# A change to a kernel

A Trainium2 kernel in raw Bass for eight cores. Each change is traced through the code before it is run; then its result is given, and at the end why.

## The inputs

The reference program's inputs, by name, type and shape, before any split over the cores:

~~~text
L0_attn_x: float32 [32, 512, 256]
L0_attn_ln_w: float32 [256]
L0_attn_ln_b: float32 [256]
L0_attn_w_xproj: float32 [256, 192]
L0_attn_w_dt: float32 [64, 256]
L0_attn_b_dt: float32 [256]
L0_attn_A_log: float32 [256, 64]
L0_attn_Dp: float32 [256]
L0_attn_w_out: float32 [256, 256]
L0_ffn_Win: float32 [256, 64]
L0_ffn_bin_: float32 [64]
L0_ffn_W1: float32 [64, 16]
L0_ffn_b1: float32 [64, 16]
L0_ffn_W2: float32 [64, 16]
L0_ffn_b2: float32 [64]
L0_ffn_Wout: float32 [64, 256]
L0_ffn_bout: float32 [256]
~~~

## The kernel

This version passes the check below. Parts that the changes do not touch are left out, as marked.

~~~python
import concourse.bass as bass
from concourse import mybir
from contextlib import ExitStack
F32 = mybir.dt.float32
BF16 = mybir.dt.bfloat16
ALU = mybir.AluOpType
ACT = mybir.ActivationFunctionType
AX = mybir.AxisListType
class Signal:
    def __init__(self, handle, per_tile, tiles):
        self.handle, self.per_tile, self.tiles = handle, per_tile, tiles
class Step:
    setup = None
    def __init__(self, r):
        self.r = r
    def of(self, signal, tile, count=None):
        per = signal.per_tile
        value = min(per * (self.r + tile) + (per if count is None else count), per * signal.tiles)
        return (signal.handle, value) if value > 0 else (self.setup.handle, 1)
def build(nc, x, per_row, x_proj, dt_proj, out_proj, bout, out, NS, M, INNER):
    TOKENS, D = x.shape
    P = 128
    H2 = D // P
    RANK = dt_proj.shape[0] - 1
    SEQ = 512
    TILES = TOKENS // P
    TC = 64
    CHUNKS = TOKENS // TC
    SEQ_TILES = SEQ // P
    G = 4
    QD = P // G
    QT = TC // G
    PARTS = 3 * H2
    TERMS = 3 * PARTS
    W = TC + 1
    UNITS = 8
    UC = P // UNITS
    NK = INNER // 2
    EPS = 1e-5
    WEIGHT_LOADS = 2
    LOAD_FIRST_DX = 4
    LEAD, LAG = 3, 2
    RING = 5
    C_RING = 4
    FIRST_STATS_X, STATS_X, NORM_X, TURN_X, SCALE_X = 0, (5, 6, 7), 2, 7, 8
    REST_U = 1
    PROJECT, B_REST, B_MIDDLE, B_LAST, SUM_DT, TAKE_T = 13, 13, 15, 15, 15, 15
    EXP_T, SUM_U, LN_U, RECIP_U, TURN_DX_FIRST, TURN_DX = 0, 1, 2, 3, 4, 9
    DX_REST, DELTA_FIRST = 9, 8
    FIRST_INPUTS = (15,15,15,15,15,15,15,15)
    Y_TURN, PLACE_C = 2, 4
    MIX, ADD_X = (13, 14), (13, 14, 15)
    LAST_Y_PARTS, LAST_Y_SUM = 2, (8, 11)
    LAST_Y, LAST_MIX, LAST_TILE = 4, 6, {7: (0, 1), 8: (2, 3), 10: (4, 5)}
    TURN_X1, COPY_X1, SUM_S, HIDDEN = 4, 4, 5, (5, 6, 7, 8)
    SUM_G, BIAS_G, SUM_F, ADD_X1 = (9, 10), 10, 12, 11
    assert H2 * NS == P and RANK + NS == P and H2 * M == P and UC * TC == 1024
    ctx = ExitStack()
    with ctx:
        def sb(name, shape, dt=F32):
            return ctx.enter_context(nc.sbuf_tensor(name, shape, dt))
        def sig(name, per_tile=1):
            return Signal(ctx.enter_context(nc.semaphore(name)), per_tile, TILES)
        delta_dram = nc.dram_tensor("delta_parts", (TILES, PARTS, P * P), BF16, kind="Internal").ap()
        dx_dram = nc.dram_tensor("dx_parts", (TILES, PARTS, P * P), BF16, kind="Internal").ap()
        b_dram = nc.dram_tensor("b_parts", (TILES, PARTS, P * P), BF16, kind="Internal").ap()
        a_dram = nc.dram_tensor("a_parts", (1, PARTS, P * P), BF16, kind="Internal").ap()
        state = sb("state", [P, 2, P, W])
        decay = sb("decay", [P, 4, UC, W])
        a_rows = sb("a_rows", [P, QD, P], BF16)
        b_rows = sb("b_rows", [P, 2, QT, P], BF16)
        delta_rows = sb("delta_rows", [P, 2, G, QD // 2, TC], BF16)
        dx_rows = sb("dx_rows", [P, 2, G, QT, P], BF16)
        c_cols = sb("c_cols", [P, 2, TC, 32])
        x_in = sb("x_in", [P, D])
        x_ln = sb("x_ln", [P, D])
        root_diag = sb("root_diag", [P, P])
        xn_t = sb("xn_t", [P, 2, H2, P])
        xd_t = sb("xd_t", [P, RING, H2, P])
        sp_t = sb("sp_t", [P, H2, P])
        sp_ln = sb("sp_ln", [P, H2, P])
        sp_e = sb("sp_e", [P, H2, P])
        sp_u = sb("sp_u", [P, H2, P])
        sp_c = sb("sp_c", [P, H2, P])
        sp_r = sb("sp_r", [P, H2, P])
        delta_parts = sb("delta_parts_sb", [P, 3, H2, P], BF16)
        dx_parts = sb("dx_parts_sb", [P, H2, 3, P], BF16)
        b_parts = sb("b_parts_sb", [P, 3, H2, P], BF16)
        dx_tok = sb("dx_tok", [P, H2, P])
        b_tok = sb("b_tok", [P, NS])
        c_t = sb("c_t", [P, C_RING, P])
        dtr_t = sb("dtr_t", [RANK + 1, P])
        y_tok = sb("y_tok", [P, P])
        z_t = sb("z_t", [P, H2, P])
        x_res = sb("x_res", [P, D])
        x1 = sb("x1", [P, D])
        x1_ln = sb("x1_ln", [P, D])
        x1_t = x1_ln[:, :].rearrange("p (h t) -> p h t", h=H2)
        hidden = sb("hidden", [P, NK, P])
        g_t = sb("g_t", [P, P])
        a_parts = hidden[:, 0:3, :].rearrange("p n t -> p (n t)").bitcast(BF16)\
                                   .rearrange("p (a h c) -> p a h c", a=3, h=H2)
        a_exp = hidden[:, 3, :].rearrange("p (h n) -> p h n", h=H2)
        y_out = sb("y_out", [P, D])
        stats = sb("stats", [P, 3, 6])
        moments = sb("moments", [P, 3, 2])
        rstd = sb("rstd", [P, 3, 2])
        wdt_sb = sb("wdt_sb", [RANK + 1, D])
        bout_sb = sb("bout_sb", [P, D])
        ident = sb("ident", [P, P])
        w2_diag = sb("w2_diag", [P, NK, M])
        g_bias = sb("g_bias", [P, 1])
        hidden_bias = sb("hidden_bias", [P, NK])
        def parts_of(packed, shapes):
            views, at = [], 0
            for a, b in shapes:
                views.append(packed[:, at:at + a * b].rearrange("p (a b) -> p a b", a=a))
                at += a * b
            assert at == packed.shape[1]
            return views
# ... lines 121 to 123 left out
        x_proj_sb = sb("x_proj_sb", list(x_proj.shape))
        wx_sb, = parts_of(x_proj_sb, ((H2, RANK + 2 * NS),))
        out_proj_sb = sb("out_proj_sb", list(out_proj.shape))
        wout_sb, win_sb, fout_sb = parts_of(out_proj_sb, ((H2, D), (H2, P), (1, D)))
        x_rec = sb("x_rec", [P, 1])
        minus_half = sb("minus_half", [P, 2])
        def ps(name, shape):
            return ctx.enter_context(nc.psum_tensor(name, shape, F32))
# ... lines 132 to 134 left out
        tr_ps = ps("tr_ps", [P, 512])
        proj_ps = ps("proj_ps", [P, 512])
        post_ps = ps("post_ps", [P, 512])
        (per_row_loaded, weights_loaded, ident_zeroed, ident_made, rows_zeroed, a_rows_zeroed, c_zeroed,
         setup_dve, setup_act, setup_done, a_split, a_written, a_loaded, ffn_setup, ffn_biased, diag_made,
         ffn_ready, late_weights) = (
            sig(name, 0) for name in (
                "per_row_loaded", "weights_loaded", "ident_zeroed", "ident_made", "rows_zeroed", "a_rows_zeroed",
                "c_zeroed", "setup_dve", "setup_act", "setup_done", "a_split", "a_written", "a_loaded", "ffn_setup",
                "ffn_biased", "diag_made", "ffn_ready", "late_weights"))
        exponent_filled = sig("exponent_filled", 16)
        decay_made = sig("decay_made", 16)
        input_filled = sig("input_filled", 16)
        input_placed = sig("input_placed", 16)
        first_placed = [sig(f"first_placed{p}", 0) for p in range(2)]
        scanned = sig("scanned", 16)
        carried = sig("carried", 4)
        c_placed = sig("c_placed", 4)
        y_summed = sig("y_summed", 2)
        y_copied = sig("y_copied", 2)
        y_turned = sig("y_turned", 2)
        z_made = sig("z_made", 2)
        b_written = sig("b_written", 64)
        delta_written = sig("delta_written", 32)
        dx_written = sig("dx_written", 64)
        delta_loaded = [sig(f"delta_loaded{h}", 128) for h in range(2)]
        rows_loaded = [sig(f"rows_loaded{k}", 128) for k in range(2)]
        x_loaded = sig("x_loaded", 16)
        stats_made = sig("stats_made", 5)
        rstd_made = sig("rstd_made")
        normed = sig("normed")
        root_placed = sig("root_placed")
        x_turned = sig("x_turned")
        x_scaled = sig("x_scaled", 4)
        projected = sig("projected")
        proj_copied = sig("proj_copied", 2)
        dt_summed = sig("dt_summed")
        t_taken = sig("t_taken", 2)
        e_made = sig("e_made")
        u_made = sig("u_made")
        ln_made = sig("ln_made")
        r_made = sig("r_made")
        softplus_steps = sig("softplus_steps", 5)
        delta_cast = sig("delta_cast")
        delta_rest = sig("delta_rest", 3)
        dx_turned = sig("dx_turned")
        dx_cast = sig("dx_cast")
        dx_rest = sig("dx_rest")
        dx_last = sig("dx_last", 2)
        b_cast = sig("b_cast", 2)
        b_rest = sig("b_rest")
        b_last = sig("b_last")
        res_loaded = sig("res_loaded", 16)
        mixed = sig("mixed")
        x1_steps = sig("x1_steps", 4)
        x1_normed = sig("x1_normed", 2)
        x1_biased = sig("x1_biased")
        x1_turned = sig("x1_turned")
        x1_copied = sig("x1_copied")
        s_summed = sig("s_summed")
        hidden_made = sig("hidden_made", NK)
        g_summed = sig("g_summed")
        g_made = sig("g_made")
        f_summed = sig("f_summed")
        out_made = sig("out_made")
        out_stored = sig("out_stored", 16)
        def is_tile(j):
            return 0 <= j < TILES
        def is_chunk(c):
            return 0 <= c < CHUNKS
        def slot_before(st, k, s):
            if s > 0:
                return st, k, s - 1
            return (st, 0, UNITS - 1) if k else (Step(st.r - 1), 1, UNITS - 1)
        def first_chunk(st, k):
            return 2 * st.r + k + 1 == 0
        def first_input_ps(s):
            return exponent_ps if s % 2 == 0 else input_ps
        def last_chunk(st, k):
            return 2 * st.r + k == CHUNKS - 1
        def exponent_of(st, k, s):
            return input_ps if last_chunk(st, k) and s % 2 else exponent_ps
        def first_units(st, slot):
            return [u for u in range(UNITS) if st.r == -1 and FIRST_INPUTS[u] == slot]
        def y_slot(st, k, after):
            return UNITS * k + after if st.r < TILES or k == 0 else LAST_Y + after // 2
        def mix_slot(st, h):
            return MIX[h] if st.r < TILES else LAST_MIX
        def post_of(st, tile):
            return post_ps if st.r + tile < TILES - 1 else input_ps[:, 512:]
        def x1_of(st, tile):
            return x1 if st.r + tile < TILES - 1 else x_in
        def run_finish(finish, st, slot):
            if st.r > TILES and slot in sum(LAST_TILE.values(), ()):
                return
            finish(st, slot)
            for s in LAST_TILE.get(slot, ()) if st.r == TILES else ():
                finish(Step(TILES + 1), s)
        def run_steps(step):
            for i in range(-LEAD, TILES + LAG):
                step(Step(i))
        def every_part_thrice(dram):
            return dram.unsqueeze(1).broadcast_to([PARTS, 3, dram.shape[1]])
        def all_parts_thrice(dram):
            return dram.unsqueeze(0).broadcast_to([3, PARTS, dram.shape[1]])
        def token_group(dram, g):
            return dram[:, g * 2 * QT * P:(g + 1) * 2 * QT * P].rearrange("r (q c) -> q r c", c=P)
        def normalise(eng, st, n, src, dst, signal, tile):
            eng.wait_ge(*st.of(signal, tile, 1))
            eng.tensor_scalar(dst[:, :], src[:, :], moments[:, n, 0:1], rstd[:, n, 1:2],
                              ALU.subtract, ALU.mult).then_inc(signal.handle, 1)
        OLD = LEAD - 1
        def softplus_rest_of_u(dve, st):
            dve.wait_ge(*st.of(u_made, OLD))
            dve.wait_ge(*st.of(softplus_steps, OLD - 1, 4))
            dve.scalar_tensor_tensor(sp_c[:, :, :], sp_u[:, :, :], -1.0, sp_e[:, :, :], ALU.add, ALU.subtract)\
               .then_inc(softplus_steps.handle, 1)
        def softplus_sum(eng, st):
            eng.wait_ge(*st.of(r_made, OLD))
            eng.wait_ge(*st.of(softplus_steps, OLD, 1))
            eng.tensor_tensor(sp_c[:, :, :], sp_c[:, :, :], sp_r[:, :, :], ALU.mult).then_inc(softplus_steps.handle, 1)
            eng.wait_ge(*st.of(softplus_steps, OLD, 2))
            eng.tensor_tensor(sp_c[:, :, :], sp_ln[:, :, :], sp_c[:, :, :], ALU.subtract)\
               .then_inc(softplus_steps.handle, 1)
            eng.wait_ge(*st.of(softplus_steps, OLD, 3))
            eng.tensor_tensor(sp_t[:, :, :], sp_t[:, :, :], sp_c[:, :, :], ALU.add).then_inc(softplus_steps.handle, 1)
            eng.wait_ge(*st.of(softplus_steps, OLD, 4))
            eng.tensor_tensor(sp_e[:, :, :], sp_t[:, :, :], xn_t[:, (st.r + OLD) % 2, :, :], ALU.mult)\
               .then_inc(softplus_steps.handle, 1)
        def rest_of_delta(eng, st):
            eng.wait_ge(*st.of(delta_cast, OLD))
            eng.wait_ge(*st.of(softplus_steps, OLD))
            eng.tensor_tensor(sp_t[:, :, :], sp_t[:, :, :], delta_parts[:, 0, :, :], ALU.subtract)\
               .then_inc(delta_rest.handle, 1)
            eng.wait_ge(*st.of(delta_rest, OLD, 1))
            eng.tensor_copy(delta_parts[:, 1, :, :], sp_t[:, :, :]).then_inc(delta_rest.handle, 1)
            eng.wait_ge(*st.of(delta_rest, OLD, 2))
            eng.tensor_tensor(delta_parts[:, 2, :, :], sp_t[:, :, :], delta_parts[:, 1, :, :], ALU.subtract)\
               .then_inc(delta_rest.handle, 1)
        def rest_of_dx(eng, st):
            eng.wait_ge(*st.of(dx_rest, OLD))
            eng.tensor_copy(dx_parts[:, :, 1, :], dx_tok[:, :, :]).then_inc(dx_last.handle, 1)
            eng.wait_ge(*st.of(dx_last, OLD, 1))
            eng.tensor_tensor(dx_parts[:, :, 2, :], dx_tok[:, :, :], dx_parts[:, :, 1, :], ALU.subtract)\
               .then_inc(dx_last.handle, 1)
        def first_of_all(st):
            return st.r + OLD == 0
        def dx_slot(st):
            return TURN_DX_FIRST if first_of_all(st) else TURN_DX
        def dx_in_psum():
            return proj_ps[:, 0:D].rearrange("p (h g q) -> p h q g", h=H2, g=G)
        def by_row_groups(tokens):
            return tokens.rearrange("p h (q g) -> p h q g", g=G)
        def b_in_psum():
            return proj_ps[:, P:P + NS]
        def both_blocks(a):
            return b_parts[:, a, :, :].rearrange("p h (b c) -> p (h b) c", c=NS)[:, 0:2 * H2:3, :]
        def load_dx(queue, st, k):
            if not is_chunk(2 * st.r + 2 + k):
                return
            queue.wait_ge(*st.of(dx_written, 1))
            queue.wait_ge(*st.of(input_filled, 0, 8 * k + 8))
            for g in range(G):
                lo = (2 * g + k) * QT * P
                queue.dma_start(dx_rows[32 * g:32 * g + TERMS, k, g, :, :].rearrange("p q c -> p (q c)"),
                             all_parts_thrice(dx_dram[st.r + 1, :, lo:lo + QT * P])
                             ).then_inc(rows_loaded[k].handle, 16)
        def write_dx(queue, st):
            queue.wait_ge(*st.of(dx_last, 2))
            for g in range(G):
                queue.dma_start(token_group(dx_dram[st.r + 2], g),
                             dx_parts[g:P:G, :, :, :].rearrange("p h a c -> p (h a) c")
                             ).then_inc(dx_written.handle, 16)
# ... lines 308 to 310 left out
        def _(sp):
# ... lines 312 to 314 left out
            def write_a():
                sp.wait_ge(a_split.handle, 1)
                for h in range(H2):
                    sp.dma_start(a_dram[:, 3 * h:3 * h + 3, :].rearrange("o a (p c) -> p (o a) c", c=P),
                                 a_parts[:, :, h, :]).then_inc(a_written.handle, 16)
            def load_a():
                sp.wait_ge(a_written.handle, 16 * H2)
                sp.wait_ge(a_rows_zeroed.handle, 1)
                for g in range(G):
                    sp.dma_start(a_rows[32 * g:32 * g + TERMS, :, :].rearrange("p q c -> p (q c)"),
                                 all_parts_thrice(a_dram[0, :, g * QD * P:(g + 1) * QD * P])
                                 ).then_inc(a_loaded.handle, 16)
            def load_delta(st, k, half):
                if not is_chunk(2 * st.r + k):
                    return
                sp.wait_ge(*st.of(exponent_filled, 0, 8 * (k - 1) + 4 * (half + 1)))
                for g in range(G):
                    lo = k * P * TC + (g * QD + half * (QD // 2)) * TC
                    sp.dma_start(delta_rows[32 * g:32 * g + TERMS, half, g, :, :].rearrange("p q t -> p (q t)"),
                                 every_part_thrice(delta_dram[st.r, :, lo:lo + QD // 2 * TC])
                                 ).then_inc(delta_loaded[half].handle, 16)
            def load_b(st, k):
                if not is_chunk(2 * st.r + 2 + k):
                    return
                sp.wait_ge(*st.of(b_written, 1))
                sp.wait_ge(*st.of(input_filled, 0, 8 * k + 8))
                for g in range(G):
                    lo = (2 * g + k) * QT * P
                    sp.dma_start(b_rows[32 * g:32 * g + TERMS, k, :, :].rearrange("p q c -> p (q c)"),
                                 every_part_thrice(b_dram[st.r + 1, :, lo:lo + QT * P])
                                 ).then_inc(rows_loaded[k].handle, 16)
            def write_b(st):
                sp.wait_ge(*st.of(b_last, 2))
                for g in range(G):
                    sp.dma_start(token_group(b_dram[st.r + 2], g),
                                 b_parts[g:P:G, :, :, :].rearrange("p a h c -> p (a h) c")
                                 ).then_inc(b_written.handle, 16)
            def write_delta(st):
                sp.wait_ge(*st.of(delta_rest, 2))
                for k in range(2):
                    sp.dma_start(
                        delta_dram[st.r + 2, :, k * P * TC:(k + 1) * P * TC].rearrange("r (p t) -> p r t", t=TC),
                        delta_parts[:, :, :, k * TC:(k + 1) * TC].rearrange("p a h t -> p (a h) t")
                    ).then_inc(delta_written.handle, 16)
            def load_x(tile):
                sp.dma_start(x_in[:, :], x[tile * P:(tile + 1) * P, :]).then_inc(x_loaded.handle, 16)
            def next_x(st):
                sp.wait_ge(*st.of(normed, LEAD))
                load_x(st.r + LEAD + 1)
# ... lines 364 to 406 left out
            first_steps()
            for i in range(TILES + LAG):
                step(Step(i))
            for written in (out_stored, b_written, delta_written, dx_written):
                sp.wait_ge(written.handle, written.per_tile * TILES)
        @block.tensor
        def _(pe):
            mm = pe.matmul
            pe.wait_ge(setup_done.handle, 1)
            def exponent(st, k, s):
                pe.wait_ge(*st.of(decay_made, 0, 8 * k + s - (1 if last_chunk(st, k) and s > 0 else 0)))
                if last_chunk(st, k) and s == 1:
                    pe.wait_ge(*st.of(input_placed, 0, UNITS))
                if st.r == 0 and k == 0 and s == 0:
                    pe.wait_ge(first_placed[0].handle, UNITS // 2)
                if s % 4 == 0:
                    pe.wait_ge(*st.of(delta_loaded[s // 4], 0, 64 * (k + 1)))
                for q in range(4 * s, 4 * s + 4):
                    last = mm(exponent_of(st, k, s)[:, (q % 4) * G * TC:(q % 4 + 1) * G * TC], a_rows[:, q, :],
                              delta_rows[:, s // 4, :, q % (QD // 2), :], start=True, stop=True)
                last.then_inc(exponent_filled.handle, 1)
            def scan_input(st, k, s):
# ... lines 429 to 439 left out
                for n in range(2):
                    q = 2 * s + n
                    last = mm(filled[:, n * 512:(n + 1) * 512], b_rows[:, kn, q, :],
                              dx_rows[:, kn, :, q, :], start=True, stop=True)
                last.then_inc(input_filled.handle, 1)
            def last_y_sum(st, part):
# ... lines 446 to 450 left out
                for q in range(QT):
                    for g in range(G):
                        t = QT * g + q
                        last = mm(input_ps[32 * g:32 * g + 32, ch], c_cols[:, 1, t, :], state[:, 1, ch, 1 + G * q + g],
                                  start=(q == 0), stop=(q == QT - 1))
                if part == LAST_Y_PARTS - 1:
                    last.then_inc(y_summed.handle, 1)
            def turn_y(st, k):
                pe.wait_ge(*st.of(y_copied, 0, k - 1))
                if k == 0:
                    pe.wait_ge(*st.of(t_taken, LEAD - 1))
                else:
                    pe.wait_ge(*st.of(x_scaled, LEAD))
                pe.transpose(tr_ps[:, 0:P], y_tok[:, :], ident[:, :]).then_inc(y_turned.handle, 1)
            def y_sum(st, k, s):
# ... lines 466 to 470 left out
                for n in range(2):
                    for g in range(G):
                        t = QT * g + 2 * s + n
                        last = mm(y_ps[32 * g:32 * g + 32, 0:P], c_cols[:, kp, t, :], state[:, kp, :, 1 + G * (2 * s + n) + g],
                                  start=(s == 0 and n == 0), stop=(s == UNITS - 1 and n == 1))
                if s == UNITS - 1:
                    last.then_inc(y_summed.handle, 1)
            def step(st):
# ... lines 479 to 481 left out
                if r == 1:
                    pe.wait_ge(late_weights.handle, 16 * WEIGHT_LOADS)
                if r == LAG:
                    pe.wait_ge(ffn_ready.handle, 1)
                for k in range(2):
# ... lines 487 to 504 left out
            def prepare(st, slot):
                r = st.r
                if slot == TURN_X and is_tile(r + LEAD):
# ... lines 508 to 513 left out
                    for h in range(H2):
                        last = mm(tr_ps[:, (2 + h) * P:(3 + h) * P], x_ln[:, h * P:(h + 1) * P], root_diag[:, :],
                                  start=True, stop=True)
                    last.then_inc(x_turned.handle, 1)
                if slot == PROJECT and is_tile(r + LEAD):
                    if r == -LEAD:
                        pe.wait_ge(weights_loaded.handle, 16 * WEIGHT_LOADS)
                    pe.wait_ge(*st.of(x_scaled, LEAD, H2))
                    pe.wait_ge(*st.of(dx_rest, LEAD - 1))
                    xn = xn_t[:, (r + LEAD) % 2, :, :]
                    for h in range(H2):
                        mm(proj_ps[:, 0:P], wx_sb[:, h, 0:RANK + NS], xn[:, h, :], start=(h == 0), stop=(h == H2 - 1))
                    for h in range(H2):
                        last = mm(b_in_psum(), xn[:, h, :], wx_sb[:, h, RANK + NS:RANK + 2 * NS],
                                  start=(h == 0), stop=(h == H2 - 1))
                    last.then_inc(projected.handle, 1)
                if slot == SUM_DT and is_tile(r + LEAD):
                    pe.wait_ge(*st.of(proj_copied, LEAD, 1))
                    pe.wait_ge(*st.of(z_made, 0, 0))
                    for h in range(H2):
                        last = mm(tr_ps[:, h * P:(h + 1) * P], wdt_sb[:, h * P:(h + 1) * P], dtr_t[:, :],
                                  start=True, stop=True)
                    last.then_inc(dt_summed.handle, 1)
                if is_tile(r + OLD) and slot == dx_slot(st):
                    pe.wait_ge(*st.of(softplus_steps, LEAD - 1))
                    pe.wait_ge(*st.of(proj_copied, LEAD - 1))
                    pe.wait_ge(*st.of(b_rest, LEAD - 1))
                    for h in range(H2):
                        last = pe.transpose(proj_ps[:, h * P:(h + 1) * P], sp_e[:, h, :], ident[:, :])
                    last.then_inc(dx_turned.handle, 1)
            def finish(st, slot):
                r = st.r
                for h in range(H2):
                    if slot == mix_slot(st, h) and is_tile(r - 1):
                        pe.wait_ge(*st.of(z_made, -1))
                        if r < TILES:
                            pe.wait_ge(*st.of(out_made, -2))
                        else:
                            pe.wait_ge(*st.of(decay_made, -1))
                        last = mm(post_of(st, -1)[:, 0:D], z_t[:, h, :], wout_sb[:, h, :],
                                  start=(h == 0), stop=(h == H2 - 1))
                        if h == H2 - 1:
                            last.then_inc(mixed.handle, 1)
                if not is_tile(r - 2):
                    return
                post = post_of(st, -2)
                if slot == TURN_X1:
                    pe.wait_ge(*st.of(x1_normed, -2))
                    for h in range(H2):
                        last = pe.transpose(post[:, h * P:(h + 1) * P], x1_ln[:, h * P:(h + 1) * P], ident[:, :])
                    last.then_inc(x1_turned.handle, 1)
                if slot == SUM_S:
                    pe.wait_ge(*st.of(x1_copied, -2))
                    for h in range(H2):
                        last = mm(post[:, 0:P], win_sb[:, h, :], x1_t[:, h, :], start=(h == 0), stop=(h == H2 - 1))
                    last.then_inc(s_summed.handle, 1)
                if slot in SUM_G:
                    part = NK // len(SUM_G)
                    at = SUM_G.index(slot) * part
                    pe.wait_ge(*st.of(hidden_made, -2))
                    for n in range(at, at + part):
                        half = n % 2
                        last = mm(post[half * M:(half + 1) * M, 2 * P:3 * P], w2_diag[:, n, :], hidden[:, n, :],
                                  start=(n < 2), stop=(n >= NK - 2))
                    if slot == SUM_G[-1]:
                        last.then_inc(g_summed.handle, 1)
                if slot == SUM_F:
                    pe.wait_ge(*st.of(g_made, -2))
                    mm(post[:, 0:D], g_t[:, :], fout_sb[:, 0, :], start=True, stop=True).then_inc(f_summed.handle, 1)
            run_steps(step)
        @block.scalar
        def _(act):
            act.dma_start(per_row_sb[:, :], per_row).then_inc(per_row_loaded.handle, 16)
            act.preload_act_table_set("natural_log_exp_and_others")
            act.wait_ge(per_row_loaded.handle, 16)
            act.activation(a_exp[:, :, :], A_log_sb, ACT.Exp).then_inc(setup_act.handle, 1)
            act.wait_ge(setup_done.handle, 1)
            act.wait_ge(weights_loaded.handle, 16 * WEIGHT_LOADS)
            act.dma_start(out_proj_sb[:, :], out_proj).then_inc(late_weights.handle, 16)
            act.dma_start(bout_sb[:, :], bout.to_broadcast([P, D])).then_inc(late_weights.handle, 16)
            def place_input(st, k, s, filled):
                act.wait_ge(*st.of(input_filled, 0, 8 * (k + 1) + s + 1))
                if s == UNITS - 1 and not first_chunk(st, k):
                    act.wait_ge(*st.of(carried, 0, 2 * k + 2))
                act.activation(state[:, (k + 1) % 2, :, 1 + 2 * G * s:1 + 2 * G * (s + 1)],
                               filled[:, :].rearrange("p (t d) -> p d t", t=2 * G),
                               ACT.Copy)\
                   .then_inc(first_placed[0].handle if first_chunk(st, k) else input_placed.handle, 1)
            def step(st):
                r = st.r
                for k in range(2):
                    for s in range(UNITS):
                        if is_chunk(2 * r + k):
                            act.wait_ge(*st.of(exponent_filled, 0, 8 * k + s + 1))
                            act.wait_ge(*st.of(scanned, 0, 8 * k + s + 1 - 4))
                            act.activation(decay[:, s % 4, :, 1:W],
                                           exponent_of(st, k, s)[:, :].rearrange("p (d t) -> p d t", t=TC),
                                           ACT.Exp).then_inc(decay_made.handle, 1)
                        before, kb, sb = slot_before(st, k, s)
                        if is_chunk(2 * before.r + kb + 1) and not first_chunk(before, kb):
                            place_input(before, kb, sb, input_ps)
                        slot = UNITS * k + s
                        for unit in first_units(st, slot):
                            if unit % 2 == 0:
                                place_input(st, 1, unit, first_input_ps(unit))
                        if slot == TAKE_T and is_tile(r + LEAD):
                            act.wait_ge(*st.of(dt_summed, LEAD))
                            act.wait_ge(*st.of(delta_rest, LEAD - 1))
                            for to, f in ((sp_ln, ACT.Abs), (sp_t, ACT.Relu)):
                                act.activation(to[:, :, :], tr_ps[:, 0:D].rearrange("p (h t) -> p h t", h=H2), f)\
                                   .then_inc(t_taken.handle, 1)
                        if slot == EXP_T and is_tile(r + LEAD - 1):
                            act.wait_ge(*st.of(t_taken, LEAD - 1))
                            act.wait_ge(*st.of(dx_turned, LEAD - 2))
                            act.activation(sp_e[:, :, :], sp_ln[:, :, :], ACT.Exp, scale=-1.0)\
                               .then_inc(e_made.handle, 1)
                        if slot == SUM_U and is_tile(r + LEAD - 1):
                            act.wait_ge(*st.of(e_made, LEAD - 1))
                            act.activation(sp_u[:, :, :], sp_e[:, :, :], ACT.Identity, bias=1.0)\
                               .then_inc(u_made.handle, 1)
                        if slot == LN_U and is_tile(r + LEAD - 1):
                            act.wait_ge(*st.of(u_made, LEAD - 1))
                            act.activation(sp_ln[:, :, :], sp_u[:, :, :], ACT.Ln).then_inc(ln_made.handle, 1)
                        if slot == RECIP_U and is_tile(r + LEAD - 1):
                            act.wait_ge(*st.of(ln_made, LEAD - 1))
                            act.activation(sp_r[:, :, :], sp_ln[:, :, :], ACT.Exp, scale=-1.0)\
                               .then_inc(r_made.handle, 1)
                        if s == PLACE_C:
                            place_c(st, k)
                        prepare(st, slot)
                        run_finish(feed_forward, st, slot)
            def place_c(st, k):
                if not is_chunk(2 * st.r + k):
                    return
                act.wait_ge(c_zeroed.handle, 1)
                act.wait_ge(*st.of(y_summed, 0, k - 1))
                act.wait_ge(*st.of(proj_copied, 0))
                for h in range(H2):
                    rows = slice(h * NS, (h + 1) * NS)
                    dst = c_cols[rows, k, :, :].rearrange("p (g q) c -> p g (q c)", g=G)
                    act.activation(dst[:, :, h:h + 34 * (QT - 1) + 1:34],
                                   c_t[RANK:P, st.r % C_RING, k * TC:(k + 1) * TC].rearrange("p (q g) -> p g q", g=G),
                                   ACT.Copy).then_inc(c_placed.handle, 1)
            def prepare(st, slot):
# ... lines 658 to 685 left out
                if slot == PROJECT:
                    act.wait_ge(*st.of(projected, LEAD))
                    act.activation(dtr_t[0:RANK, :], proj_ps[0:RANK, 0:P], ACT.Copy).then_inc(proj_copied.handle, 1)
                    act.wait_ge(*st.of(c_placed, LEAD - C_RING))
                    act.activation(c_t[RANK:P, (st.r + LEAD) % C_RING, :], proj_ps[RANK:P, 0:P], ACT.Copy)\
                       .then_inc(proj_copied.handle, 1)
                    act.wait_ge(*st.of(b_written, LEAD - 1))
# ... lines 693 to 698 left out
            def feed_forward(st, slot):
                if not is_tile(st.r - 2):
                    return
                post = post_of(st, -2)
                if slot == COPY_X1:
                    act.wait_ge(*st.of(x1_turned, -2))
                    act.activation(x1_t[:, :, :], post[:, 0:D].rearrange("p (h t) -> p h t", h=H2), ACT.Copy)\
                       .then_inc(x1_copied.handle, 1)
                if slot == BIAS_G:
                    act.wait_ge(*st.of(g_summed, -2))
                    act.activation(g_t[:, :], post[:, 2 * P:3 * P], ACT.Identity, bias=g_bias[:, 0:1])\
                       .then_inc(g_made.handle, 1)
                if slot not in HIDDEN:
# ... lines 712 to 718 left out
                for n in range(at, at + part):
                    act.activation(hidden[:, n, :], post[:, 0:P], ACT.Relu, bias=hidden_bias[:, n:n + 1],
                                   scale=by_pair[:, 0, n:n + 1]).then_inc(hidden_made.handle, 1)
            run_steps(step)
        @block.vector
        def _(dve):
            def made(signal):
                count = [0]
                def then(op):
                    count[0] += 1
                    op.then_inc(signal.handle, 1)
                    dve.wait_ge(signal.handle, count[0])
                return then
            then = made(setup_dve)
            dve.memset(hidden[:, 0:3, :], 0.0)
            dve.memset(b_parts[:, :, :, :].rearrange("p a h c -> p (a h c)").bitcast(F32), 0.0)
            dve.memset(dtr_t[RANK:RANK + 1, :], 1.0)
            dve.memset(g_bias[M:P, :], 0.0)
            then(dve.memset(minus_half[:, :], -0.5))
# ... lines 738 to 741 left out
            def split_a():
                dve.wait_ge(setup_act.handle, 1)
                rest = a_exp[:, :, :]
                then(dve.tensor_scalar(rest, rest, -1.0, None, ALU.mult))
                for a in range(3):
                    for h in range(H2):
                        part = a_parts[:, a, h, h * NS:(h + 1) * NS]
                        then(dve.tensor_copy(part, a_exp[:, h, :]))
                        if a < 2:
                            then(dve.tensor_tensor(a_exp[:, h, :], a_exp[:, h, :], part, ALU.subtract))
                dve.engine_nop().then_inc(a_split.handle, 1)
            def ffn_constants():
                then = made(ffn_setup)
                then(dve.tensor_scalar(hidden_bias[:, :], by_pair[:, 0, :], b2_bin[:, 0, 1:2], None, ALU.mult))
                then(dve.tensor_tensor(hidden_bias[:, :], hidden_bias[:, :], by_pair[:, 1, :], ALU.add))
                then(dve.tensor_copy(g_bias[0:M, :], b2_bin[0:M, 0, 0:1]))
                dve.engine_nop().then_inc(ffn_biased.handle, 1)
            def step(st):
                r = st.r
                for k in range(2):
                    for s in range(UNITS):
# ... lines 763 to 765 left out
                        if is_chunk(2 * r + k):
# ... lines 767 to 774 left out
                            dve.tensor_tensor_scan(stretch, decay[:, s % 4, :, :].rearrange("p d t -> p (d t)"),
                                                   stretch, 0.0, ALU.mult, ALU.add).then_inc(scanned.handle, 1)
                        for c in range(2):
                            if UNITS * k + s == y_slot(st, c, Y_TURN + 1) and is_chunk(2 * r + c - 2):
# ... lines 779 to 783 left out
            def copy_y(st, k):
                dve.wait_ge(*st.of(y_summed, 0, k - 1))
                dve.wait_ge(*st.of(y_turned, 0, k - 2))
                sums = y_ps if 2 * st.r + k - 2 < CHUNKS - 1 else input_ps
                dve.tensor_copy(y_tok[:, :].rearrange("p (g q) -> p g q", g=G),
                                sums[:, 0:P].rearrange("p (q g) -> p g q", g=G)).then_inc(y_copied.handle, 1)
            def place_first(s):
                dve.wait_ge(input_filled.handle, s + 1)
                dve.tensor_copy(state[:, 0, :, 1 + 2 * G * s:1 + 2 * G * (s + 1)],
                                first_input_ps(s)[:, :].rearrange("p (t d) -> p d t", t=2 * G)
                                ).then_inc(first_placed[1].handle, 1)
            def make_z(st, k):
                dve.wait_ge(*st.of(y_turned, 0, k - 1))
                dve.wait_ge(*st.of(mixed, -2))
                tokens = slice(k * TC, (k + 1) * TC)
                dve.tensor_tensor(z_t[:, :, tokens].rearrange("p h (q g) -> p h q g", g=G),
                                  tr_ps[:, 0:P].rearrange("p (g q h) -> p h q g", g=G, h=H2),
                                  xd_t[:, (st.r - 1) % RING, :, tokens].rearrange("p h (q g) -> p h q g", g=G),
                                  ALU.add).then_inc(z_made.handle, 1)
            def prepare(st, slot):
                r = st.r
# ... lines 805 to 833 left out
                    dve.scalar_tensor_tensor(x_ln[:, :], x_in[:, :], moments[:, 0, 0:1],
                                             rstd[:, 1, 0:1].broadcast_to([P, D]), ALU.subtract, ALU.mult)\
                       .then_inc(normed.handle, 1)
                if slot == (B_REST if r >= 0 else PROJECT):
                    dve.wait_ge(*st.of(b_cast, LEAD, 1))
                    dve.wait_ge(*st.of(b_last, LEAD - 1))
                    dve.tensor_tensor(b_tok[:, :], b_in_psum(), b_parts[:, 0, 0, 0:NS], ALU.subtract)\
                       .then_inc(b_rest.handle, 1)
                if slot == (B_LAST if r >= 0 else PROJECT + 1):
                    dve.wait_ge(*st.of(b_cast, LEAD))
                    dve.wait_ge(*st.of(b_rest, LEAD))
                    dve.tensor_tensor(both_blocks(2), b_tok[:, :].unsqueeze(1).broadcast_to([P, H2, NS]),
                                      both_blocks(1), ALU.subtract).then_inc(b_last.handle, 1)
            def stats_of_x(st, tile, part):
                if part == 0:
                    dve.wait_ge(*st.of(x_loaded, tile))
                    dve.bn_stats(stats[:, 0, :], x_in[:, :]).then_inc(stats_made.handle, 1)
                if part == 1:
                    dve.wait_ge(*st.of(stats_made, tile, 1))
                    dve.bn_aggr(moments[:, 0, :], stats[:, 0, :]).then_inc(stats_made.handle, 1)
                    dve.wait_ge(*st.of(stats_made, tile, 2))
                    dve.tensor_scalar(rstd[:, 0, 0:1], moments[:, 0, 1:2], EPS, None, ALU.add)\
                       .then_inc(stats_made.handle, 1)
                if part == 2:
                    dve.wait_ge(*st.of(stats_made, tile, 3))
                    dve.reciprocal(x_rec[:, :], rstd[:, 0, 0:1]).then_inc(stats_made.handle, 1)
                    dve.wait_ge(*st.of(stats_made, tile, 4))
                    dve.tensor_scalar(rstd[:, 0, 1:2], x_rec[:, :], moments[:, 0, 1:2], EPS, ALU.mult, ALU.add)\
                       .then_inc(stats_made.handle, 1)
            def add_x(st, part):
                if part == 0:
                    dve.wait_ge(*st.of(mixed, -1))
                    dve.wait_ge(*st.of(res_loaded, -1))
                    dve.tensor_tensor(x1_of(st, -1)[:, :], post_of(st, -1)[:, 0:D], x_res[:, :], ALU.add)\
                       .then_inc(x1_steps.handle, 1)
                if part == 1:
                    dve.wait_ge(*st.of(x1_steps, -1, 1))
                    dve.bn_stats(stats[:, 2, :], x1_of(st, -1)[:, :]).then_inc(x1_steps.handle, 1)
                if part == 2:
                    dve.wait_ge(*st.of(x1_steps, -1, 2))
                    dve.bn_aggr(moments[:, 2, :], stats[:, 2, :]).then_inc(x1_steps.handle, 1)
                    dve.wait_ge(*st.of(x1_steps, -1, 3))
                    dve.tensor_scalar(rstd[:, 2, 0:1], moments[:, 2, 1:2], EPS, None, ALU.add)\
                       .then_inc(x1_steps.handle, 1)
            def finish(st, slot):
                r = st.r
                for part in range(3):
                    if slot == (ADD_X[part] if r < TILES else LAST_MIX) and is_tile(r - 1):
                        add_x(st, part)
                if not is_tile(r - 2):
                    return
                post, x1_tile = post_of(st, -2), x1_of(st, -2)
                if slot == 0 and r >= TILES:
                    normalise(dve, st, 2, x1_tile, x1_ln, x1_normed, -2)
                if slot == ADD_X1:
                    dve.wait_ge(*st.of(f_summed, -2))
                    dve.wait_ge(*st.of(x1_biased, -2))
                    dve.wait_ge(*st.of(out_stored, -3))
                    dve.tensor_tensor(y_out[:, :], post[:, 0:D], x1_tile[:, :], ALU.add).then_inc(out_made.handle, 1)
            run_steps(step)
        @block.gpsimd
        def _(pool):
            pool.memset(ident[:, :], 0.0).then_inc(ident_zeroed.handle, 1)
            pool.wait_ge(ident_zeroed.handle, 1)
            pool.affine_select(out=ident[:, :], in_=ident[:, :], compare_op=ALU.not_equal, fill=1.0, base=0,
                               pattern=[[-1, P]], channel_multiplier=1).then_inc(ident_made.handle, 1)
            for half in range(2):
                pool.memset(state[:, 0, 64 * half:64 * (half + 1), 0], 0.0).then_inc(carried.handle, 1)
            pool.memset(decay[:, :, :, 0], 0.0)
            pool.memset(b_rows[:, :, :, :].rearrange("p k q c -> p (k q c)").bitcast(F32), 0.0)
            pool.wait_ge(setup_done.handle, 1)
            def carry(st, k, half):
                c = 2 * st.r + k
                if not (is_chunk(c) and is_chunk(c + 1)):
                    return
                ch = slice(64 * half, 64 * (half + 1))
                pool.wait_ge(*st.of(scanned, 0, 8 * k + 4 * (half + 1)))
                dst = state[:, (k + 1) % 2, ch, 0]
                if k == 1 and st.r % SEQ_TILES == SEQ_TILES - 1:
                    pool.memset(dst, 0.0).then_inc(carried.handle, 1)
                else:
                    pool.tensor_copy(dst, state[:, k, ch, W - 1]).then_inc(carried.handle, 1)
            def w2_diagonals():
                last = w2_diag[:, NK - 1, :]
                pool.tensor_tensor(last, ident[:, 0:M], ident[:, M:2 * M], ALU.add).then_inc(diag_made.handle, 1)
                pool.wait_ge(diag_made.handle, 1)
                for n in range(NK):
                    op = pool.tensor_scalar(w2_diag[:, n, :], last, by_pair[:, 2, n:n + 1], None, ALU.mult)
                op.then_inc(ffn_ready.handle, 1)
            def zero(z, signal):
                z = z.bitcast(F32)
                for at in range(0, z.shape[1], 1024):
                    last = pool.memset(z[:, at:at + 1024], 0.0)
                last.then_inc(signal.handle, 1)
            def root_of_x(st, tile):
                pool.wait_ge(*st.of(stats_made, tile))
                pool.tensor_tensor(rstd[:, 1, :], rstd[:, 0, :], minus_half[:, :], ALU.pow)\
                    .then_inc(rstd_made.handle, 1)
                pool.wait_ge(*st.of(rstd_made, tile))
                pool.wait_ge(*st.of(x_turned, tile - 1))
                pool.tensor_scalar(root_diag[:, :], ident[:, :], rstd[:, 1, 1:2], None, ALU.mult)\
                    .then_inc(root_placed.handle, 1)
            def step(st):
                r = st.r
                new = is_tile(r + LEAD)
                old = is_tile(r + LEAD - 1) and r + LEAD - 1 > 0
                if is_tile(r - 2):
                    pool.wait_ge(*st.of(x1_steps, -2))
                    pool.wait_ge(*st.of(s_summed, -3))
                    pool.tensor_tensor(rstd[:, 2, 1:2], rstd[:, 2, 0:1], minus_half[:, 0:1], ALU.pow)\
                        .then_inc(x1_normed.handle, 1)
                    if r < TILES:
                        normalise(pool, st, 2, x1, x1_ln, x1_normed, -2)
                if new and r <= 0:
                    root_of_x(st, LEAD)
                if r == -LEAD:
                    zero(dx_rows[:, :, :, :, :].rearrange("p k g q c -> p (k g q c)"), rows_zeroed)
                if r == -LEAD + 1:
                    zero(delta_rows[:, :, :, :, :].rearrange("p k g q t -> p (k g q t)"), rows_zeroed)
                    for k in range(2):
                        for at in range(0, TC, TC // 2):
                            last = pool.memset(c_cols[:, k, at:at + TC // 2, :], 0.0)
                    last.then_inc(c_zeroed.handle, 1)
                    w2_diagonals()
                if old and r >= 0:
                    softplus_sum(pool, st)
                carry(st, 0, 0)
                if old:
                    rest_of_delta(pool, st)
                carry(st, 0, 1)
                if r == LAG:
                    pool.wait_ge(late_weights.handle, 16 * WEIGHT_LOADS)
                if is_tile(r - 2):
                    pool.wait_ge(*st.of(x1_normed, -2))
                    x1_tile = x1_of(st, -2)
                    pool.tensor_tensor(x1_tile[:, :], x1_tile[:, :], bout_sb[:, :], ALU.add)\
                        .then_inc(x1_biased.handle, 1)
                if old:
                    rest_of_dx(pool, st)
                carry(st, 1, 0)
                if r >= 0 and is_tile(r + LEAD + 1):
                    root_of_x(st, LEAD + 1)
                carry(st, 1, 1)
            run_steps(step)
def kernel(L0_attn_x, L0_attn_ln_w, L0_attn_ln_b, L0_attn_w_xproj, L0_attn_w_dt, L0_attn_b_dt, L0_attn_A_log,
           L0_attn_Dp, L0_attn_w_out, L0_ffn_Win, L0_ffn_bin_, L0_ffn_W1, L0_ffn_b1, L0_ffn_W2, L0_ffn_b2,
           L0_ffn_Wout, L0_ffn_bout):
    import numpy as np
    import concourse.bacc as bacc
    from concourse.bass_utils import run_bass_kernel_spmd
    def halves(v):
        return np.asarray(v).reshape(2, 128).T
    def inner_pairs(v):
        m, inner = v.shape
        return np.asarray(v).reshape(m, inner // 2, 2).transpose(2, 0, 1)
    x = np.asarray(L0_attn_x)
    cores = 8
    A_log, W1, b1, W2 = (np.asarray(v) for v in (L0_attn_A_log, L0_ffn_W1, L0_ffn_b1, L0_ffn_W2))
    (D, NS), (M, INNER), RANK = A_log.shape, W2.shape, np.asarray(L0_attn_w_dt).shape[0]
    def by_rows(w):
        w = np.asarray(w)
        return w.reshape(2, 128, -1).transpose(1, 0, 2).reshape(128, -1)
    def twice(w):
        return np.concatenate([w, w])
    def doubled(w):
        w = np.asarray(w).reshape(2, 128, 1, -1).transpose(1, 0, 2, 3)
        return np.concatenate([w, w], axis=2).reshape(128, -1)
    w_xproj = np.asarray(L0_attn_w_xproj)
    column = lambda v: np.asarray(v).reshape(-1, 1)
    per_row = np.concatenate(
        [by_rows(A_log), halves(L0_attn_ln_w), halves(L0_attn_ln_b), halves(L0_attn_Dp)]
        + [inner_pairs(v).reshape(2 * M, -1) for v in (W1, b1, W2)]
        + [twice(inner_pairs(v).transpose(1, 0, 2).reshape(M, INNER)) for v in (b1, W2)]
        + [twice(column(L0_ffn_b2)), twice(column(L0_ffn_bin_))], axis=1)
    weights = {
        "per_row": per_row,
        "x_proj": by_rows(np.concatenate([w_xproj[:, :RANK], w_xproj[:, RANK + NS:], w_xproj[:, RANK:RANK + NS]],
                                         axis=1)),
        "dt_proj": np.concatenate([np.asarray(L0_attn_w_dt), np.asarray(L0_attn_b_dt).reshape(1, -1)]),
        "out_proj": np.concatenate([by_rows(L0_attn_w_out), doubled(L0_ffn_Win),
                                    twice(np.asarray(L0_ffn_Wout))], axis=1),
        "bout": np.asarray(L0_ffn_bout).reshape(1, -1),
    }
    weights = {f"in_{name}": np.ascontiguousarray(v) for name, v in weights.items()}
    x_cores = np.ascontiguousarray(x.reshape(cores, -1, x.shape[-1]))
    inputs = [{"in_x": x_cores[c], **weights} for c in range(cores)]
    nc = bacc.Bacc("TRN2", target_bir_lowering=False, num_devices=1)
    args = [nc.dram_tensor(name, v.shape, mybir.dt.from_np(v.dtype), kind="ExternalInput").ap()
            for name, v in inputs[0].items()]
    args.append(nc.dram_tensor("out", x_cores[0].shape, F32, kind="ExternalOutput").ap())
    build(nc, *args, NS=NS, M=M, INNER=INNER)
    result = run_bass_kernel_spmd(nc, inputs, core_ids=list(range(cores)))
    return np.concatenate([result.results[c]["out"] for c in range(cores)]).reshape(x.shape)
~~~

## The check

Each version is built for the chip and then run in the instruction-level simulator with its race detector on. The run must end, and the outputs must be finite and agree with the reference within bounds. A version can fail by a data race, a semaphore race, a deadlock, NaN or inf, wrong values, a read of memory that it has not written, or a refusal by the build. The simulator fills memory that was never written with NaN and refuses most reads of bytes that still belong to an earlier tile.

## Change 1, to the kernel above

~~~diff
--- before.py
+++ after.py
@@ -188,7 +188,6 @@
         mixed = sig("mixed")
         x1_steps = sig("x1_steps", 4)
         x1_normed = sig("x1_normed", 2)
-        x1_biased = sig("x1_biased")
         x1_turned = sig("x1_turned")
         x1_copied = sig("x1_copied")
         s_summed = sig("s_summed")
@@ -577,9 +576,10 @@
                                   start=(n < 2), stop=(n >= NK - 2))
                     if slot == SUM_G[-1]:
                         last.then_inc(g_summed.handle, 1)
+                        mm(post[:, 0:D], dtr_t[RANK:RANK + 1, :], bout_sb[RANK:RANK + 1, :], start=True, stop=False)
                 if slot == SUM_F:
                     pe.wait_ge(*st.of(g_made, -2))
-                    mm(post[:, 0:D], g_t[:, :], fout_sb[:, 0, :], start=True, stop=True).then_inc(f_summed.handle, 1)
+                    mm(post[:, 0:D], g_t[:, :], fout_sb[:, 0, :], start=False, stop=True).then_inc(f_summed.handle, 1)
             run_steps(step)
         @block.scalar
         def _(act):
@@ -590,7 +590,7 @@
             act.wait_ge(setup_done.handle, 1)
             act.wait_ge(weights_loaded.handle, 16 * WEIGHT_LOADS)
             act.dma_start(out_proj_sb[:, :], out_proj).then_inc(late_weights.handle, 16)
-            act.dma_start(bout_sb[:, :], bout.to_broadcast([P, D])).then_inc(late_weights.handle, 16)
+            act.dma_start(bout_sb[RANK:RANK + 1, :], bout).then_inc(late_weights.handle, 16)
             def place_input(st, k, s, filled):
                 act.wait_ge(*st.of(input_filled, 0, 8 * (k + 1) + s + 1))
                 if s == UNITS - 1 and not first_chunk(st, k):
@@ -887,7 +887,6 @@
                     normalise(dve, st, 2, x1_tile, x1_ln, x1_normed, -2)
                 if slot == ADD_X1:
                     dve.wait_ge(*st.of(f_summed, -2))
-                    dve.wait_ge(*st.of(x1_biased, -2))
                     dve.wait_ge(*st.of(out_stored, -3))
                     dve.tensor_tensor(y_out[:, :], post[:, 0:D], x1_tile[:, :], ALU.add).then_inc(out_made.handle, 1)
             run_steps(step)
@@ -961,13 +960,6 @@
                 if old:
                     rest_of_delta(pool, st)
                 carry(st, 0, 1)
-                if r == LAG:
-                    pool.wait_ge(late_weights.handle, 16 * WEIGHT_LOADS)
-                if is_tile(r - 2):
-                    pool.wait_ge(*st.of(x1_normed, -2))
-                    x1_tile = x1_of(st, -2)
-                    pool.tensor_tensor(x1_tile[:, :], x1_tile[:, :], bout_sb[:, :], ALU.add)\
-                        .then_inc(x1_biased.handle, 1)
                 if old:
                     rest_of_dx(pool, st)
                 carry(st, 1, 0)
~~~

### Trace

1. The diff, hunk by hunk.
 - The semaphore `x1_biased` is no longer declared.
 - PE `finish`: after the last SUM_G matmul has its `g_summed` increment, a matmul is added from `dtr_t[RANK:RANK + 1, :]` and `bout_sb[RANK:RANK + 1, :]` into `post[:, 0:D]`, start=True, stop=False. SUM_F becomes start=False.
 - ACT setup: `bout` is loaded into one row of `bout_sb`, not broadcast; the increment of `late_weights` stays.
 - DVE ADD_X1 loses its wait on `x1_biased`.
 - Pool `step` loses the `late_weights` wait, the `x1_normed` wait and the add of `bout_sb` to x1.

2. Sizes. The slices by h of P columns and the view `(h t)` give D = H2·P. With D = 256, H2 = 2; `H2 * NS == P` gives NS = 64, `RANK + NS == P` gives RANK = 64, and `H2 * M == P` gives M = 64. The new operands are [1, 128] and [1, 256] at partition 64, both in SBUF, both F32, and the output is [128, 256]. Partition 64 is a legal row start and the contraction sizes agree (1 and 1). The output takes 1 KiB of a 2 KiB bank.

3. Are both rows written before the first read? `dve.memset(dtr_t[RANK:RANK + 1, :], 1.0)` runs in the DVE setup, and ACT's copy writes only `dtr_t[0:RANK, :]`, so row 64 stays 1.0. PE opens with `pe.wait_ge(setup_done.handle, 1)`; the lines raising it are left out. SUM_DT already reads that row through `dtr_t[:, :]`. For `bout_sb` row 64, PE waits at r == 1 for `late_weights` at 16·2 = 32, and the two ACT DMAs give 16 each, so 32 means both have landed. The first bias matmul is at r = 2. `bout` is `(1, D)` and the destination is [1, 256]. These reads are sound.

4. Does the accumulation give the right sum? The bias matmul with start=True clears the written-bits of the whole bank over all four quadrants, then sets columns 0:256. The G sum at 256:384 is complete by then, since the bias follows its last matmul, and only bits are cleared, so the G data stays readable. At slot 12 SUM_F runs with start=False on columns 0:256, whose bits are set, and adds. On PE between slots 10 and 12, `mix_slot` is 13 or 14 for r < TILES, so nothing else clears that bank there. At r = TILES, slot 10 also runs `finish(Step(TILES + 1), 4)` and `5`, but `post_of` gives `post_ps` for tile TILES-2 and `input_ps[:, 512:]` for tile TILES-1: different banks. For tile TILES-1 itself, Step(TILES+1) keeps slots 9, 10, 12 on its own bank. The value is bias + g·fout, then + x1 on DVE: as before apart from rounding.

5. The removed waits. `x1_biased` ordered Pool's change of x1 before DVE's read; that change is gone. Does Pool's `normalise`, which reads x1, still precede the next overwrite by `add_x`? The chain is `x1_normed` (2 per tile) → TURN_X1 → `x1_turned` → `x1_copied` → `s_summed` → hidden → G → `f_summed`, on which DVE's ADD_X1 at slot 11 waits, ahead of `add_x` at slots 13 to 15. It holds. Does the lost Pool wait on `x1_normed` expose `rstd[:, 2, 1:2]`? The next Pool pow waits `s_summed` for tile r-3, which lies behind the same chain, so the old reader has finished. No fault here.

6. Does the bias matmul overwrite something still being read? Columns 0:128 held the S sum that ACT reads for `hidden`. SUM_G waits `st.of(hidden_made, -2)`, the full NK of that tile, before any G matmul, so those reads are over.

7. What else touches the bank at that moment? ACT at BIAS_G: `act.wait_ge(*st.of(g_summed, -2))`, then `act.activation(g_t[:, :], post[:, 2 * P:3 * P], ...)`, reading columns 256:384 on 128 partitions of `post_ps`. `post_ps` is [P, 512] F32, 2 KiB: exactly one bank. PE's program order is the last G matmul (increments `g_summed`), then the bias matmul with no wait. So when `g_summed` reaches 1 (r = 2, tile 0), ACT may read the bank while PE writes columns 0:256 of it, in all four quadrants.

8. Does any line order those two? ACT's read signals `g_made`, and PE waits for that only at SUM_F, after the bias matmul. The bias matmul carries no increment of its own, and ACT's read waits for no later PE instruction. `g_summed` covers only the matmuls before it. Neither direction is ordered. The Trainium skill's PSUM page states that TensorE writing and ScalarE reading one bank × quadrant collide even at disjoint columns, so guarding must go by bank. In the old code every PE write here came after `g_made`. `turn_y` likewise waits `x_scaled` before writing `tr_ps[:, 0:P]`.

9. The pair recurs for each tile: a middle step r = 5 has tile 3 with `g_summed` at 4, and the last, r = TILES+1, has it in the second half of `input_ps`, also one bank. Could the bias matmul always finish first? Both become eligible as the last G matmul completes, and the PE stream is pipelined, so its 256 columns follow directly while ACT starts on the semaphore. Nothing forces separation.

10. Weighing. Operands, loads, accumulation and removed waits close. The space shrinks by one semaphore. What remains is the unordered same-bank pair of steps 7 and 8, present on the first finished tile and every later one. The byte ranges are disjoint, so values would probably be right in a simulator; the fault is a PSUM bank conflict, which a race check by bank should report first. The residual doubt is whether that check works by bank or by byte. The forecast is a failure by a data race.

Verdict before the run: it fails with a data race (chance of passing: 14 in 100).

### Result

The version failed with a data race.

~~~text
PsumBankConflict: PSUM bank conflict (core 0): Activation READ(post_ps) and the earlier PE WRITE(post_ps) both use PSUM bank 7, partitions 0-31, and nothing orders them: the earlier instruction is PE instruction #627 and engine Activation is only synchronized with PE instructions through #626.
Prior Instruction I-1917 :  PE Matmult out=[dt.float32@post_ps_set:[[512, 128], [1, 256]]] in=[dt.float32@bout_sb_set+16384:[[256, 1], [1, 256]], dt.float32@dtr_t_set+8192:[[128, 1], [1, 128]]] start_tensor_calc=True stop_tensor_calc=False tile_size=(32, 128) tile_position=(64, 0) 
Current Instruction I-6787 : ACT Activation wait:S[g_summed]>=1 out=[dt.float32@g_t_set:[[128, 128], [1, 128]]] in=[dt.float32@post_ps_set+256:[[512, 128], [1, 128]], dt.float32@g_bias_set:[[1, 128], [1, 1]], 1, 0] func=ActivationFunctionType.Identity  update:S[g_made]++1
~~~

## Trying a fix

Steps 7 and 8 found it: ACT's BIAS_G read of `post_ps` waits `g_summed`, raised by PE instruction #626, while the bias Matmult, #627, writes the same bank 7. A repair must let `g_summed` cover #627; moving the increment there does.

~~~diff
--- before.py
+++ after.py
@@ -576,6 +576,7 @@
                                   start=(n < 2), stop=(n >= NK - 2))
                     if slot == SUM_G[-1]:
+                        last = mm(post[:, 0:D], dtr_t[RANK:RANK + 1, :], bout_sb[RANK:RANK + 1, :],
+                                  start=True, stop=False)
                         last.then_inc(g_summed.handle, 1)
-                        mm(post[:, 0:D], dtr_t[RANK:RANK + 1, :], bout_sb[RANK:RANK + 1, :], start=True, stop=False)
                 if slot == SUM_F:
                     pe.wait_ge(*st.of(g_made, -2))
~~~

Matmuls complete in order, so the increment on the bias matmul covers the G sums too. ACT's read follows it, and SUM_F follows that read through `g_made`. The count stays one per tile. The start flag clears only written-bits, so G data in columns 256:384 survives. The residual risks are the one-row operand at partition 64 and a hidden fault from the removed Pool waits; steps 2 to 6 leave both small. Chance of passing: 88 in 100.

The patched version passed the check.

The pass confirms that an increment on the bias matmul orders both PE writes before ACT's read; no run was made on a chip. The patch cures the fault and keeps the bias sum on PE, ahead of the wait for `g_made`. It gives up only the overlap of that matmul with BIAS_G, which was the conflict itself. The try's "must" is too strong: issuing the bias matmul in SUM_F, after the wait for `g_made`, would also order it, behind ACT's read.

## Why change 1 failed

The Trainium skill's PSUM page gives the rule: TensorE writing and ScalarE reading one bank and quadrant must be ordered, even at disjoint columns. Before the change, the wait for `g_made` ahead of SUM_F kept PE's next write behind BIAS_G's read.

A chip would be harmed if the two overlap: that page measures this kind of pair as `PSUM_COLLISION`, mostly with wrong data for the reader. This kernel on a chip: not run.

The trace in hindsight. The forecast of the failure was right. Steps 7 and 8 decided it.

Step 9's "Both become eligible as the last G matmul completes" hides a difference: the bias matmul carries no semaphore wait; only ACT's read waits for `g_summed`.

Step 9's "also one bank" for `input_ps` rests on a left-out declaration; step 3 rests on left-out lines for `setup_done`. Step 8's wait of `turn_y` on `x_scaled` is there only for k = 1, since k = 0 waits for `t_taken`, and the lines that scale are left out. Step 5's order, "ahead of `add_x` at slots 13 to 15", fails at r = TILES, where `add_x` runs at slot 6 before ADD_X1 at 11. The sum there goes to `x_in`, so x1 stays safe.

The failing run settles step 10's doubt: the check works by bank. The patched version's pass bears out the operands, the accumulation and the removed waits as far as the check reaches.

To carry over. When a matmul is added behind one that carries a semaphore increment, check which engine that increment releases, whether it then touches the same PSUM bank and quadrant, even at other columns, and whether anything else orders the two.
